# Step timetable of the pipelined GNN kernel: chunk sums, second-window adds, edge groups, residual loads and product shares moved to other steps

A Trainium2 kernel in Tile, reviewed for correctness before it was run.

## The reference

~~~python
import numpy as np
import jax
import jax.numpy as jnp
def _softmax(x, axis=-1):
    return jax.nn.softmax(x, axis=axis)
def _gelu(x):
    return jax.nn.gelu(x, approximate=True)
def _silu(x):
    return jax.nn.silu(x)
def _sigmoid(x):
    return jax.nn.sigmoid(x)
def _layernorm(x, axis=-1, eps=1e-05):
    m = jnp.mean(x, axis=axis, keepdims=True)
    v = jnp.var(x, axis=axis, keepdims=True)
    return (x - m) / jnp.sqrt(v + eps)
def _scatter_add(tgt, idx, src, axis=0):
    return tgt.at[idx].add(src)
def _segment_sum(src, seg, n):
    return jax.ops.segment_sum(src, seg, n)
kernel_name = 'mk_gnn_preln_d1_gnn_r8_1a4c0d'
def setup_inputs(seed: int=0):
    np.random.seed(seed)
    _w = jnp.asarray
    def _rec_inputs():
        import jax
        import jax.numpy as jnp
        _gk = jax.random.key(seed)
        x = -0.0005121 + 1.001 * jax.random.normal(jax.random.fold_in(_gk, 1), (6250, 64), jnp.float32)
        _s = jax.random.randint(jax.random.fold_in(_gk, 2), (100000,), 0, 6250, jnp.int32)
        _d = jax.random.randint(jax.random.fold_in(_gk, 3), (100000,), 0, 6250, jnp.int32)
        _loop = jnp.arange(6250, dtype=jnp.int32)
        src = jnp.concatenate([_s, _d, _loop])
        dst = jnp.concatenate([_d, _s, _loop])
        _o = jnp.argsort(dst, stable=True)
        src = src[_o]
        dst = dst[_o]
        edge_attr_64 = -8.16379e-05 + 0.999858 * jax.random.normal(jax.random.fold_in(_gk, 12), (206250, 64), jnp.float32)
        return (x, src, dst, edge_attr_64)
    x, src, dst, edge_attr_64 = _rec_inputs()
    def _L0_gnn_setup():
        import jax, jax.numpy as jnp
        import numpy as np
        N_NODES = 6250
        N_EDGES = 200000
        HID = 64
        key = jax.random.key(seed)
        ks = jax.random.split(key, 8)
        node_feat = jax.random.normal(ks[0], (N_NODES, HID), dtype=jnp.float32)
        edge_feat = jax.random.normal(ks[1], (N_EDGES, HID), dtype=jnp.float32)
        src = jax.random.randint(ks[2], (N_EDGES,), 0, N_NODES, dtype=jnp.int32)
        dst = jax.random.randint(ks[3], (N_EDGES,), 0, N_NODES, dtype=jnp.int32)
        s1 = 1.0 / np.sqrt(HID)
        s2 = 1.0 / np.sqrt(2 * HID)
        W1 = jax.random.uniform(ks[4], (HID, 2 * HID), jnp.float32, -s1, s1)
        b1 = jax.random.uniform(ks[5], (2 * HID,), jnp.float32, -s1, s1)
        W2 = jax.random.uniform(ks[6], (2 * HID, HID), jnp.float32, -s2, s2)
        b2 = jax.random.uniform(ks[7], (HID,), jnp.float32, -s2, s2)
        return {'node_feat': node_feat, 'edge_feat': edge_feat, 'src': src, 'dst': dst, 'W1': W1, 'b1': b1, 'W2': W2, 'b2': b2}
    _L0_gnn_all = _L0_gnn_setup()
    _L0_gnn_in = {k: v for k, v in _L0_gnn_all.items() if k in ('W1', 'b1', 'W2', 'b2')}
    del _L0_gnn_all
    return {'x': x, 'src': src, 'dst': dst, 'edge_attr_64': edge_attr_64, 'L0_gnn_W1': _L0_gnn_in['W1'], 'L0_gnn_b1': _L0_gnn_in['b1'], 'L0_gnn_W2': _L0_gnn_in['W2'], 'L0_gnn_b2': _L0_gnn_in['b2']}
def reference(x, src, dst, edge_attr_64, L0_gnn_W1, L0_gnn_b1, L0_gnn_W2, L0_gnn_b2):
    import jax
    import jax.numpy as jnp
    def _L0_gnn_ref(node_feat, edge_feat, src, dst, W1, b1, W2, b2):
        import jax, jax.numpy as jnp
        import numpy as np
        N_NODES = 6250
        N_EDGES = 200000
        HID = 64
        msg = node_feat[src] + edge_feat
        agg = jax.ops.segment_sum(msg, dst, num_segments=node_feat.shape[0])
        h = jax.nn.relu(agg @ W1 + b1)
        return h @ W2 + b2
    h = jnp.maximum(_layernorm(x, axis=-1), 0.0)
    x = x + _L0_gnn_ref(h, edge_attr_64, src, dst, L0_gnn_W1, L0_gnn_b1, L0_gnn_W2, L0_gnn_b2)
    return x
_drawn_inputs = setup_inputs
def setup_inputs(seed=0):
    import zlib
    import numpy as np
    out = dict(_drawn_inputs(seed))
    spreads = {}
    factors = {'L0_gnn_b1': 7.07, 'L0_gnn_b2': 3.761}
    for name, (base, spread) in spreads.items():
        noise = np.random.default_rng([zlib.crc32(name.encode()), seed]).standard_normal(out[name].shape)
        drawn = base * np.exp(spread * noise) if base else spread * noise
        out[name] = jnp.asarray(drawn.astype(out[name].dtype))
    for name, factor in factors.items():
        out[name] = (out[name] * factor).astype(out[name].dtype)
    return out
~~~

## The kernel before

This version passed the check below.

Parts that the change does not touch are left out, as marked.

~~~python
import math
from contextlib import ExitStack
import concourse.bass as bass
import concourse.tile as tile
from concourse import mybir
from concourse.bass import ds
from concourse.masks import make_identity
from concourse._compat import with_exitstack
F32 = mybir.dt.float32
BF16 = mybir.dt.bfloat16
I32 = mybir.dt.int32
I16 = mybir.dt.int16
U16 = mybir.dt.uint16
F8 = mybir.dt.float8e4
F32R = mybir.dt.float32r
AF = mybir.ActivationFunctionType
OP = mybir.AluOpType
AX = mybir.AxisListType
PSUM = bass.MemoryType.PSUM
P = 128
N = 6250
E = 206250
D = 64
HID = 128
EPS = 1e-5
NP = 126
J = 8
G = -(-E // (P * J))
GN = 256
GB = 2
W = 42
CN = 42
JQ = 4
JP = 3
CT = JQ * JP
CE = CT * P
CQ = JP * P
QS = (0, 9, 20, 24)
WQ = 18
QP = 32
assert WQ <= QP and JQ * QP == 128 and QS[-1] + WQ == CN
WR = 64
WR_BITS = 6
ACOLS = N + W + WR
GP = 24
GA = G - GP
EA = GA * P * J
JL = 4
assert (E - (G - 1) * P * J) <= P * JL and J % JL == 0
HI = 49
LO_BITS = 7
DST_BITS = 13
V = 3
SLOTS = 128
K = V * HI
NX = 14
BT = 84
BN = V * BT
NW = 22
SB = 3
ST = 6
STEPS = BT // ST
FRESH = 9
SC = ST * V
TURNS = (2, 8, 12)
TURN = ((0, "k"), (1, "0"), (2, "1"), (2, "v"), (3, "p"))
CHUNKS = ((7, 9), (10, 11), (13, 14))
TAKE = 1
PLACE = 3
GROUPS = (1, 10)
LAYERS = {10: 1, 13: 1}
LAST = 14
MORE = V * LAST
assert NW % 2 == 0 and MORE <= FRESH * SC
TILES = NW * BT + LAST
NWIN = TILES - NX
NS = NWIN * V
IC = -(-NWIN // P)
PC = -(-IC // 2)
FAR = 16383
NC = NS // CN
CV = CN // V
assert NC * CN == NS and BN % CN == 0 and CV * V == CN and NX == CV
RC = P // JQ
NT = -(-NC // RC)
L1 = 256
NR = GN * P * J // L1 // P
QA = 96
assert QA > GA // 2
DUMP = N + 2
A8 = 8
WS = 4
WL = 5
WE = 6
ONE = 0x38
MARK = 0x4300
EB = 36
HT = 18
R = 7 * EB
assert EB % HT == 0 and HT % ST == 0 and 32 * WS == P and 32 * WL >= K
HEAD_US = 1.7
STEP_US = 1.28
GATHER_US = 2.0
WORDS_US = 1.7
LAND_US = 4.0
NEED_P = N - 31 * GP - 6
OPENING_US = 8.0
@with_exitstack
def gnn_kernel(ctx: ExitStack, tc: tile.TileContext, x, src_t, dst_t, dst_g, edge, w1, b1, w2, b2, out):
    nc = tc.nc
    start = [b * BN - (NX * V if b > SB else 0) for b in range(NW + 1)] + [NS]
    while start[-1] < N:
        start.append(min(start[-1] + BN, N))
    NB = len(start) - 1
    pairs = [(start[b + 1] - start[b]) // 2 for b in range(NB)]
    assert max(pairs) == NP and 2 * sum(pairs) == N and start[NW] + MORE == NS
    def nodes(b):
        return start[b + 1] - start[b] + (MORE if b == NW - 1 else 0)
    def columns_of_block(b):
        return BN + (MORE if b == NW - 1 else 0)
    def block_of(n):
        b = min(n // STEPS, NW - 1)
        return b, n - b * STEPS
    consts = ctx.enter_context(tc.tile_pool(name="consts", bufs=1))
    dram = ctx.enter_context(tc.tile_pool(name="dram", bufs=1, space=bass.MemoryType.DRAM))
    ps = ctx.enter_context(tc.tile_pool(name="ps", bufs=2, space=PSUM))
    work = ctx.enter_context(tc.tile_pool(name="work", bufs=2))
    small = ctx.enter_context(tc.tile_pool(name="small", bufs=1))
    table = dram.tile([HI * P, D], F32, name="table")
    packed = dram.tile([QA * 2 * P * J, 1], I32, name="packed")
    agg = consts.tile([P, ACOLS], F32, name="sums")
    h2 = consts.tile([P, HI, 2 * D], F32R, name="h2")
    kq = consts.tile([P, 2, R, 2, 2], BF16, name="kq")
    kv = consts.tile([P, R, 2, 2], BF16, name="kv")
    late = ctx.enter_context(tc.tile_pool(name="late", bufs=1))
    pools = [tc.tile_pool(name=n, bufs=1, reuse_waits="tile") for n in ("lists", "other")]
# ... lines 137 to 139 left out
    firsts_i = small.tile([P, NR], I32, name="firsts_i")
    nc.sync.dma_start(firsts_i.unsqueeze(2), dst_g.rearrange("q h (r k) -> q (h r) k", k=L1)[:, :, 0:1])
    src = pr.tile([P, (GA + GA % 2) * J], I32, name="src")
    nc.scalar.dma_start(src, src_t[:, :(GA + GA % 2) * J])
    dstn = pr.tile([P, 2, P * J], I32, name="dstn")
    nc.sync.dma_start(dstn, dst_g)
    firstp_i = small.tile([1, GP + GA % 2], I32, name="firstp_i")
    nc.scalar.dma_start(firstp_i.rearrange("o (q h k) -> o q h k", h=2, k=1),
                        dst_g[GA // 2:G // 2, :, 0:1].unsqueeze(0))
    xl = consts.tile([P, HI, D], F32, tag="x", name="xl")
    nc.sync.dma_start(xl[:, :HI - 1, :], x[:N - N % P, :].rearrange("(h l) d -> l h d", l=P))
    nc.gpsimd.memset(xl[:, HI - 1, :], 0.0)
    nc.sync.dma_start(xl[:N % P, HI - 1, :], x[N - N % P:, :])
    zero = small.tile([P, 1], F32, name="zero")
    nc.vector.memset(zero, 0.0)
    starts = small.tile([1, NT * RC], F32, name="starts")
    nc.vector.memset(starts, 0.0)
    ones = consts.tile([P, P], F32, name="ones")
    nc.vector.memset(ones, 1.0)
    onesb = small.tile([P, P], BF16, name="onesb")
    nc.vector.memset(onesb, 1.0)
    minus = small.tile([P, P], BF16, name="minus")
    nc.vector.memset(minus, -1.0)
    ln_one = small.tile([P, 1], F32, name="ln_one")
    nc.vector.memset(ln_one, math.log(ONE) - P * math.log(256.0))
    root = small.tile([P, 1], F32, name="root")
    nc.scalar.activation(root, zero, AF.Sqrt)
    HW = V * P
    iota_hw = small.tile([P, IC + 1], F32, name="iota_hw")
    nc.gpsimd.iota(iota_hw, pattern=[[HW, IC + 1]], base=0, channel_multiplier=0,
                   allow_small_or_imprecise_dtypes=True)
    iota_v = pr.tile([P, P], F32, name="iota_v")
    nc.gpsimd.iota(iota_v, pattern=[[V, P]], base=-HW, channel_multiplier=0,
                   allow_small_or_imprecise_dtypes=True)
    nfirst = small.tile([P, IC], F32, name="nfirst")
    nc.gpsimd.iota(nfirst, pattern=[[HW, IC]], base=0, channel_multiplier=V,
                   allow_small_or_imprecise_dtypes=True)
    shift = consts.tile([P, 2 * P], F32, name="shift")
# ... lines 178 to 180 left out
    iota = consts.tile([P, WR], F32, name="iota")
    nc.gpsimd.iota(iota, pattern=[[1, WR]], base=0, channel_multiplier=0,
                   allow_small_or_imprecise_dtypes=True)
    iota_a = consts.tile([P, A8], BF16, name="iota_a")
    nc.gpsimd.iota(iota_a, pattern=[[4, A8]], base=P, channel_multiplier=0,
                   allow_small_or_imprecise_dtypes=True)
    iota_w = consts.tile([P, WE], BF16, name="iota_w")
    nc.gpsimd.iota(iota_w, pattern=[[1, WE]], base=P, channel_multiplier=0,
                   allow_small_or_imprecise_dtypes=True)
    edge_w = small.tile([P, 4], F32, name="edge_w")
    for k, of in enumerate((1.0 - W, 0.5, WQ - 0.5)):
        nc.gpsimd.memset(edge_w[:, k:k + 1], of)
    needed = small.tile([1, GP], F32, name="needed")
    nc.gpsimd.iota(needed, pattern=[[31, GP]], base=NEED_P, channel_multiplier=0,
                   allow_small_or_imprecise_dtypes=True)
    begins_i = pr.tile([P, NC], I32, name="begins_i")
    nc.gpsimd.iota(begins_i, pattern=[[CV, NC]], base=P, channel_multiplier=-1)
    row_e = small.tile([1, JQ], F32, name="row_e")
    nc.gpsimd.iota(row_e, pattern=[[CQ, JQ]], base=0, channel_multiplier=0, allow_small_or_imprecise_dtypes=True)
    row_n = small.tile([1, RC, JQ], F32, name="row_n")
# ... lines 201 to 203 left out
    iota_q = small.tile([P, CQ], I16, name="iota_q")
    nc.gpsimd.iota(iota_q, pattern=[[CN, CQ]], base=CN - 1, channel_multiplier=0)
    select = consts.tile([P, W], F32, name="select")
# ... lines 207 to 213 left out
    below = small.tile([P, P], BF16, name="below")
    nc.gpsimd.affine_select(below, onesb, pattern=[[1, P]], compare_op=OP.is_gt, fill=0.0,
                            base=0, channel_multiplier=-1)
    srcl = pr.tile([P, 2, P, J], I32, name="srcl")
    nc.vector.memset(srcl[64:96], FAR << DST_BITS)
    squares_at, rows_at, junk_at = 0, HI * D, ACOLS - L1 // 2
    stat_at = rows_at + 11 * L1
    assert stat_at + 4 * HI <= junk_at
    firsts = small.tile([P, NR], F32, name="firsts")
    nc.vector.tensor_copy(firsts, firsts_i)
    from_hw = pr.tile([P, NR, IC + 1], BF16, name="from_hw")
    nc.vector.tensor_tensor(from_hw, firsts.unsqueeze(2).to_broadcast([P, NR, IC + 1]),
                            iota_hw.unsqueeze(1).to_broadcast([P, NR, IC + 1]), op=OP.is_ge)
    n_hw = small.tile([P, NR], F32, name="n_hw")
    nc.vector.tensor_reduce(n_hw, from_hw, AX.X, OP.add)
    rest = small.tile([P, NR], F32, name="rest")
    nc.vector.scalar_tensor_tensor(rest, n_hw, -float(HW), firsts, op0=OP.mult, op1=OP.add)
    in_hw = pr.tile([P, NR, IC], BF16, name="in_hw")
    nc.vector.tensor_tensor(in_hw, from_hw[:, :, :IC], from_hw[:, :, 1:], op=OP.subtract)
    less = pr.tile([P, NR, P], BF16, tag="less", name="less")
    nc.vector.tensor_tensor(less, rest.unsqueeze(2).to_broadcast([P, NR, P]),
                            iota_v.unsqueeze(1).to_broadcast([P, NR, P]), op=OP.is_lt)
    pf = ps.tile([P, IC], F32, tag="po", name="pf", bufs=1)
# ... lines 237 to 239 left out
    row = small.tile([P, IC], F32, name="row")
    nc.vector.tensor_scalar(row, pf, float(P * NR - 1), 0.0, op0=OP.add, op1=OP.max)
    row_i = small.tile([P, IC], I32, name="row_i")
    nc.vector.tensor_copy(row_i, row)
    middle = small.tile([P, IC], F32, name="middle")
    nc.vector.tensor_scalar(middle, row, float(L1), float(L1 // 2), op0=OP.mult, op1=OP.add)
    nhalf = small.tile([P, IC], F32, name="nhalf")
# ... lines 247 to 250 left out
    first = small.tile([P, IC, 2], F32, name="first")
    first_i = small.tile([P, IC], I32, name="first_i")
    rows_of = {}
    def fetch_row(i):
        at = rows_at + i * L1 if i < 11 else squares_at + (i - 11) * L1
        rows_of[i] = agg[:, at:at + L1].bitcast(I32)
        gather(rows_of[i], dst_g.rearrange("q h (r k) -> (q h r) k", k=L1), row_i[:, i:i + 1])
# ... lines 258 to 266 left out
    rel = consts.tile([P, NT * RC, JQ, JP], BF16, name="rel")
    dst_p = consts.tile([P, GP, J], I32, name="dst_p")
    rel_p = dst_p.bitcast(F32)
    base_i = consts.tile([1, GP], I32, name="base_i")
    row2 = small.tile([P, GP], F32, name="row2")
    begins = small.tile([P, NC], F32, name="begins")
    starts_i = small.tile([1, NC], I32, name="starts_i")
    cols = small.tile([P, NT + 1], F32, name="cols")
    cols_i = small.tile([P, NT], I32, name="cols_i")
    known = {}
    def chunk_starts(c0, c1, tag="po", bufs=1):
        px = ps.tile([P, GN], F32, tag=tag, name="pstart", bufs=bufs)
# ... lines 279 to 288 left out
    def chunk_quarters(t0, t1):
        n = (t1 - t0) * RC
        assert n <= JP * RC
        quarters = late.tile([P, JP * RC, JQ], F32, tag="dstq", bufs=2, name="quarters")[0:1, :n]
# ... lines 293 to 295 left out
    def chunk_columns(t0, t1, tag="po", bufs=1):
        px = ps.tile([P, NT + 1], F32, tag=tag, name="pcols", bufs=bufs)
        quarters = known.pop(("q", t0))
        rows = [(t, quarters[:, (t - t0) * RC:(t - t0 + 1) * RC, :]) for t in range(t0, t1)]
        if t0 == 0:
            rows.append((NT, row_n))
        for t, of in rows:
            nc.tensor.matmul(px[:, t:t + 1], of.rearrange("o c q -> o (c q)"), ones[0:1, 0:1], start=True, stop=True)
# ... lines 304 to 312 left out
    def fetch_dst(t):
        dsts[t] = late.tile([P, CQ], I32, tag="dstq", bufs=2, name="dstq")
# ... lines 315 to 321 left out
    def chunk_turn(t):
        relq = known.pop(("n", t)).rearrange("r (p k) -> r k p", k=JP)
        pt = ps.tile([P, JP, P], F32, tag="po", name="pdst", bufs=1)
# ... lines 325 to 330 left out
    bank = ps.tile([P, 512], F32, name="bank", bufs=1)
    nc.vector.memset(bank, 0.0)
    units = []
    for b in range(NW):
        c0 = start[b] // CN
        c1 = c0 + nodes(b) // CN
        units += [(b, c, min(c1 - c, GB), i) for i, c in enumerate(range(c0, c1, GB))]
    assert sum(unit[2] for unit in units) == NC
    of_block = [[u for u, unit in enumerate(units) if unit[0] == b] for b in range(NW)]
    first_edges = {}
    def load_chunk(u, k):
# ... lines 342 to 344 left out
        if k == 0:
            first_edges[u] = nc.values_load_multi_w_load_instructions(
                starts_i[0:1, c:c + n], engines=[mybir.EngineType.SP], min_val=0, max_val=G * P * J - CE,
                skip_runtime_bounds_check_because="sums of edges before, at most that by a min")[1]
            feats[u] = {}
        if k < n:
            feats[u][k] = work.tile([P, CT, D], F32, name="feat", bufs=4)
# ... lines 352 to 358 left out
    def chunk_hot(u):
        _, c, n, _ = units[u]
        hot_of[u] = work.tile([P, GB, CT, WQ], F32, tag="hotf", name="hotf")
# ... lines 362 to 365 left out
    def chunk_sum(u, c):
        _, _, n, i = units[u]
        at = (i * GB + c) * D
        for k in range(JP):
            for q in range(JQ):
                j = q * JP + k
                nc.tensor.matmul(bank[q * QP:q * QP + WQ, at:at + D], hot_of[u][:, c, j, :], feats[u][c][:, j, :],
                                 start=(k == 0), stop=(k == JP - 1))
        for k in range(c, c + 1 if c < n - 1 else GB):
            load_chunk(u + 2, k)
    def take_sums(b):
        n = sum(units[u][2] for u in of_block[b]) * D
        by_node[b] = spare["by_node"]
        nc.scalar.activation(by_node[b][:, :n], bank[:, :n], AF.Copy)
    def ring_runs(b, a, z):
        if b % 2 == 0:
            return [(a, z, a)]
        own = FRESH * SC
        runs = [(0, own, BN), (own, BN, own), (BN, BN + MORE, own - MORE)]
        return [(max(a, u), min(z, v), c + max(a, u) - u) for u, v, c in runs if max(a, u) < min(z, v)]
# ... lines 386 to 397 left out
    def tiles_of(g):
        return J if g < G - 1 else JL
    to_add = []
    done_at = [0] * G
# ... lines 402 to 413 left out
    def sum_group(g, tiles):
# ... lines 415 to 422 left out
        nc.scalar.activation(sum_p, pa, AF.Copy)
        to_add.append((g, sum_p))
    def read_bases(g, n):
        got = nc.values_load_multi_w_load_instructions(
# ... lines 427 to 429 left out
    xh = xl
    stat = agg[:, stat_at:stat_at + 4 * HI].rearrange("p (k h) -> p k h", k=4)
    mean, var, rs, t = (stat[:, k, :] for k in range(4))
    thirds = [(0, 16), (16, 32), (32, HI)]
    squares = {}
    def wide(a, h0, h1):
# ... lines 436 to 480 left out
    for h in range(2):
        n = (GA + 1 - h) // 2
        pt = ps.tile([P, J, P], F32, tag="pc", name="psrc")
# ... lines 484 to 486 left out
    firstp = small.tile([1, GP], F32, name="firstp")
    nc.vector.tensor_copy(firstp, firstp_i[:, GA % 2:])
    pe = ps.tile([P, GP], F32, tag="po", name="pe", bufs=1)
# ... lines 490 to 498 left out
    identb = consts.tile([P, P], BF16, name="identb")
# ... lines 500 to 512 left out
    ring = ctx.enter_context(pools[1]).tile([P, HI, (STEPS + FRESH) * SC], F32R, name="ring")
    nc.vector.tensor_copy(identb, ident)
    w1s = consts.tile([P, HID], F32, name="w1s")
    nc.sync.dma_start(w1s[:D, :], w1)
    nc.sync.dma_start(w1s[D:, :], w1)
    w2s = consts.tile([HID, D], F32, name="w2s")
    nc.sync.dma_start(w2s, w2)
    b1s = consts.tile([HID, 1], F32, name="b1s")
    nc.sync.dma_start(b1s, b1.rearrange("(p o) -> p o", o=1))
    b2s = consts.tile([NP, D], F32, name="b2s")
    nc.sync.dma_start(b2s, b2.partition_broadcast(NP))
    src_p = consts.tile([P, GP * J], I32, name="src_p")
# ... lines 525 to 530 left out
    def table_rows(index, tmp):
        nc.vector.tensor_scalar(tmp, index, LO_BITS, None, op0=OP.logical_shift_right)
        nc.vector.tensor_scalar(index, index, P - 1, None, op0=OP.bitwise_and)
        nc.vector.scalar_tensor_tensor(index, index, float(HI), tmp, op0=OP.mult, op1=OP.add)
    def find_groups():
        nc.vector.tensor_scalar(base_i, row2[0:1, :], 0.0, float(N - 1), op0=OP.max, op1=OP.min)
        nc.vector.tensor_tensor(rel_p, dst_p, row2.unsqueeze(2).to_broadcast([P, GP, J]), op=OP.subtract)
    inside = small.tile([P, PC + 1], F32, name="inside")
    nc.vector.memset(inside, 0.0)
    words_of = {}
    def fetch_words(i0, n, p, index):
        words_of[i0] = late.tile([P, 2, SLOTS], I32, name="words", bufs=2)
# ... lines 543 to 548 left out
    def unpack(i0, n, p, base, checked):
        words = words_of.pop(i0)[:p, :n]
        code = late.tile([P, 3, 2, 2, SLOTS], I16, name="code")
        both = code[:p, 0, :, :n]
        low = words.bitcast(I16).rearrange("p i (s o) -> p i s o", o=2)[..., 0]
        node = late.tile([P, 2, SLOTS], I32, name="node")[:p, :n]
        near = late.tile([P, 2, SLOTS], I16, name="near")[:p, :n]
        upper = late.tile([P, 2, SLOTS], I16, name="upper")[:p, :n]
# ... lines 557 to 561 left out
        def offsets():
            for i in range(n):
                nc.vector.tensor_scalar(near[:, i], node[:, i], base[:, i:i + 1], float(V + 1),
                                        op0=OP.subtract, op1=OP.min)
            nc.vector.tensor_scalar(near, near, -1.0, float(HI), op0=OP.max, op1=OP.mult)
        def columns_of():
            nc.vector.tensor_tensor(both[:, 1], near, upper, op=OP.add)
# ... lines 569 to 578 left out
    def turn_keys(i, p):
        code = unpacked[i]
        pk = ps.tile([P, 512], F32, tag="pv", name="pk").rearrange("s (q i k) -> s q i k", q=2, k=2)
# ... lines 582 to 585 left out
    def turn_values(i, p):
        code = unpacked.pop(i)
        pw = ps.tile([P, 512], F32, tag="po", name="pw", bufs=1)[:, :2 * P].rearrange("s (i k) -> s i k", k=2)
# ... lines 589 to 597 left out
    def key_copies(i, q, cols):
        pk = turned["k", i] if q == 0 else turned.pop(("k", i))
        for a, n, at in in_ring(cols):
            nc.scalar.activation(
# ... lines 602 to 617 left out
    def unpack_pair(i0):
        n = min(2, IC - i0)
        return unpack(i0, n, P, nfirst[:, i0:i0 + n], min(P, NWIN - i0 * P) if n == 1 else P)
    SX = (SB + 1) * BT - NX
    def columns(i):
        a, z = i * P, min(i * P + P, NWIN)
        mid = min(max(SX, a), z)
        return [(u - a, v - a, u + o) for u, v, o in ((a, mid, 0), (mid, z, NX)) if u < v]
    second_n = consts.tile([1, NX], I32, name="second_n")
    second_b = small.tile([NX, 1], F32, name="second_b")
    flags = {}
    def second_flags():
        ends = small.tile([P, IC + 1], F32, name="ends")
        nc.vector.memset(ends[:, IC:], float(EA))
        nc.vector.tensor_scalar(ends[:, :IC], first[:, :, 0], float(EA), None, op0=OP.min)
        pn = ps.tile([P, IC], F32, tag="po", name="pnext", bufs=1)
        nc.tensor.matmul(pn, shift[:, P:], ends[:, :IC], start=True, stop=False)
        nc.tensor.matmul(pn, shift[:, :P], ends[:, 1:], start=False, stop=True)
        flag = small.tile([P, IC], BF16, name="flag")
        nc.vector.scalar_tensor_tensor(flag, pn, -float(SLOTS), ends[:, :IC], op0=OP.add, op1=OP.is_gt)
        flags["ends"], flags["flag"] = ends, flag
    def second_ranks():
        flag, ends = flags["flag"], flags["ends"]
        prk = ps.tile([P, IC], F32, tag="po", name="prk", bufs=1)
# ... lines 642 to 645 left out
        fl = small.tile([P, 4, IC], F32, name="fl")
# ... lines 647 to 652 left out
        pick = late.tile([P, IC, NX], F32, tag="part", name="pick")
        nc.vector.tensor_tensor(pick, rank.unsqueeze(2).to_broadcast([P, IC, NX]),
                                iota[:, 1:NX + 1].unsqueeze(1).to_broadcast([P, IC, NX]), op=OP.is_equal)
        flags["pick"], flags["of"], flags["one"] = pick, of, one
    def second_words():
        pick, of, one = flags["pick"], flags["of"], flags["one"]
        pxn = ps.tile([P, 2 + NX], F32, tag="po", name="pxn", bufs=1)
        px, pn = pxn[:, :2], pxn[:, 2:]
        for i in range(IC):
            nc.tensor.matmul(px[:NX, :], pick[:, i, :], of[:, i, :], start=(i == 0), stop=(i == IC - 1))
        for i in range(IC):
            nc.tensor.matmul(pn[:1, :], one[:, i:i + 1], pick[:, i, :], start=(i == 0), stop=(i == IC - 1))
        second_i = small.tile([NX, 1], I32, name="second_i")
        nc.vector.tensor_copy(second_i, px[:NX, 1:2])
        nc.vector.tensor_scalar(second_b, px[:NX, 0:1], float(V), None, op0=OP.subtract)
        nc.vector.tensor_scalar(second_n, pn[:1, :], float(DUMP), float(DUMP), op0=OP.add, op1=OP.min)
        queue.insert(0, (WORDS_US / 2, lambda: fetch_words(2 * PC, 1, NX, [second_i[:, :]])))
    RP = 4
    bad = small.tile([P, 2 + 2 * RP], F32, name="bad")
    sums_of = small.tile([P, 3], F32, name="sums_of")
    found = small.tile([1, 5], F32, name="found")
    def outside(k):
        over = ps.tile([P, 512], F32, tag="po", name="over", bufs=1)[:, :GP * J]
        nc.scalar.activation(over, rel_p.rearrange("p g j -> p (g j)"), AF.Relu, scale=1.0 if k else -1.0,
                             bias=edge_w[:, 0:1] if k else 0.0, accum_out=bad[:, k:k + 1])
    def inside_rel(n):
        part, k = divmod(n, 2)
        m = NC * CT // RP
        a = rel[:, :NC].rearrange("p c q k -> p (c q k)")[:, part * m:(part + 1) * m]
        over = ps.tile([P, 512], F32, tag="po", name="over", bufs=1)[:, :m]
        nc.scalar.activation(over, a, AF.Sign, scale=-1.0 if k else 1.0, bias=edge_w[:, 1 + k:2 + k],
                             accum_out=bad[:, 2 + n:3 + n])
    def limits():
# ... lines 686 to 690 left out
        pb = ps.tile([P, 3], F32, tag="po", name="pb", bufs=1)
        nc.tensor.matmul(pb, ones, sums_of, start=True, stop=True)
        known["b"] = pb
    odd_i = small.tile([1, 1], I32, name="odd_i")
# ... lines 695 to 702 left out
    NSTEP = -(-TILES // ST)
    codes = {}
    hots = {}
    AHEAD = 2
    def encode(k):
        c, n = k * EB % R, min(EB, TILES - k * EB)
        at = work.tile([P, EB, 2, A8], BF16, name="at", bufs=1)
        of = work.tile([P, EB, 2, WE], BF16, name="of", bufs=1)
# ... lines 711 to 720 left out
    def rows_of_tiles(j):
# ... lines 722 to 724 left out
        o, n = j * HT % EB, min(HT, TILES - j * HT)
        hot = work.tile([P, HT, (WS + WL) * A8], I32, name="hot")
        for k, c, m in ((0, 0, WS), (1, WS * A8, WL)):
            nc.vector.tensor_tensor(
                hot[:, :n, c:c + m * A8].rearrange("s i (w a) -> s i w a", a=A8),
                at[:, o:o + n, k].unsqueeze(2).to_broadcast([P, n, m, A8]),
                of[:, o:o + n, k, :m].unsqueeze(3).to_broadcast([P, n, m, A8]), op=OP.mult)
        hots[j] = hot.bitcast(F8)
    def count(n):
        t0, m = n * ST, min(ST, TILES - n * ST)
        hot = hots[t0 // HT]
        pc = ps.tile([P, 2, 512], F32, tag="pc", name="pc")
        for j in range(m):
            k, q = divmod(j, ST // 2)
            i = t0 % HT + j
            nc.tensor.matmul(pc[:, k, q * K:(q + 1) * K], hot[:, i, :P], hot[:, i, P:P + K],
                             start=True, stop=True)
        b, s = block_of(n)
        (_, _, c), = ring_runs(b, s * SC, s * SC + m * V)
        to = ring[:, :, c:c + m * V]
        if m == ST:
            nc.scalar.activation(to.rearrange("p h (k m) -> p h k m", k=2),
                                 pc[:, :, :ST // 2 * K].rearrange("p k (m h) -> p h k m", h=HI), AF.Copy)
        else:
            assert m <= ST // 2
            nc.scalar.activation(to, pc[:, 0, :m * K].rearrange("p (m h) -> p h m", h=HI), AF.Copy)
    def products(b, a, z):
        if a == 0:
            pvs[b] = ps.tile([P, 512], F32, tag="pv", name="pv")[:, :columns_of_block(b)]
        c = ring_from(b)
        for h in range(a, z):
            nc.tensor.matmul(pvs[b], h2[:, h, :], ring[:, h, c:c + columns_of_block(b)], start=(h == 0), stop=(h == HI - 1))
    after = consts.tile([P, HI * D], F32, tag="x", name="after")
    XB = 4
    spare = {}
    at = [0]
    def cut(n):
        at[0] += n
        assert at[0] <= HI * D
        return after[:, at[0] - n:at[0]]
    kept = [(b, min(b + XB, NW), b // XB % 2) for b in range(0, NW, XB)] + [(NW, NB, 2)]
    xs = [cut(n * 2 * D)[:NP].rearrange("p (b k d) -> p b k d", b=n, k=2) for n in (XB, XB, NB - NW)]
    xs_of = {b: xs[slot][:, b - b0] for b0, b1, slot in kept for b in range(b0, b1)}
    hids = [cut(BN)]
    spare["sum_p"] = cut(GB * W).rearrange("p (b w) -> p b w", b=GB)
    spare["by_node"] = cut(columns_of_block(NW - 1) // CN * D)
    tail = spare["by_node"][:, 3 * GB * D:3 * GB * D + NX * V]
    assert 3 * GB * D + NX * V <= columns_of_block(NW - 1) // CN * D
    hids.append(spare["by_node"][:, :BN])
    hots_p = [cut(J * W) for _ in range(GB)]
    hids.append(hots_p[0][:, :BN])
    spare["hotp"] = [a.rearrange("p (j w) -> p j w", j=J) for a in hots_p]
    SECONDS = [(SB + 1) * STEPS + FRESH + 8 + k for k in range(-(-NX // 2))]
    def add_products(b):
        pv = pvs.pop(b)
        n = nodes(b)
        for a, z, c in at_columns(b, 0, n):
            to = agg[:, start[b] + a:start[b] + z]
            nc.vector.tensor_tensor(to, to, pv[:, c:c + z - a], op=OP.add)
        if b == SB:
            for a, z, c in at_columns(b, n, n + NX * V):
                nc.vector.tensor_copy(tail[:, a - n:z - n], pv[:, c:c + z - a])
    def add_seconds(k):
        n = min(2, NX - k)
        node = nc.values_load_multi_w_load_instructions(
            second_n[0:1, k:k + n], engines=[mybir.EngineType.DVE], min_val=0, max_val=DUMP,
            skip_runtime_bounds_check_because="sums of a node's number and 0, at most DUMP by a min")[1]
        for j in range(n):
            to = agg[:, ds(node[j], V)]
            nc.vector.tensor_tensor(to, to, tail[:, (k + j) * V:(k + j + 1) * V], op=OP.add)
    def residual(g):
        b0, b1, slot = kept[g]
        b = b0
        while b < b1:
            z = b + 1
            while z < b1 and pairs[z] == pairs[b]:
                z += 1
            to = xs[slot][:, b - b0:z - b0]
            if pairs[b] < NP:
                nc.vector.memset(to[pairs[b] // 64 * 64:], 0.0)
            nc.sync.dma_start(to[:pairs[b]], x[start[b]:start[z], :].rearrange("(b p k) d -> p b k d", p=pairs[b], k=2))
            b = z
    def add_b2(g):
        b0, b1, slot = kept[g]
        n = 2 * (b1 - b0)
        to = xs[slot][:, :b1 - b0].rearrange("p b k d -> p (b k) d")
        nc.vector.tensor_tensor(to, to, b2s.unsqueeze(1).to_broadcast([NP, n, D]), op=OP.add)
    outs = {}
    def mlp_hidden(b, k=0):
        n = start[b + 1] - start[b]
        made[b >= NW] = start[b + 1]
        ph = ps.tile([P, BN], F32, tag="pc" if k else "po", name="ph", bufs=2 if k else 1)
        nc.tensor.matmul(ph[:, :n], w1s, agg[:, start[b]:start[b + 1]], start=True, stop=True)
        outs[b] = hids[k]
        nc.scalar.activation(outs[b][:, :n], ph[:, :n], AF.Relu, bias=b1s)
    def mlp_product(b, k=0):
        hid = outs[b]
        po = ps.tile([P, 2, D], F32, tag="pc" if k else "po", name="po", bufs=2 if k else 1)
        for k in range(2):
            nc.tensor.matmul(po[:pairs[b], k, :], hid[:, k:2 * pairs[b]:2], w2s, start=True, stop=True)
        outs[b] = po
    def mlp_add(b):
        y = xs_of[b][:pairs[b]]
        nc.vector.tensor_tensor(y, outs.pop(b)[:pairs[b]], y, op=OP.add)
    def mlp_store(b):
        nc.sync.dma_start(out[start[b]:start[b + 1], :].rearrange("(p k) d -> p k d", k=2), xs_of[b][:pairs[b]])
    parts_of = {}
    def load_h(g):
        parts_of[g] = work.tile([P, J, D], F32, name="pfeat", bufs=4)
# ... lines 834 to 840 left out
    def fetch_h(g):
        if g not in parts_of:
            load_h(g)
        for j in range(tiles_of(g)):
            queue.append((GATHER_US, lambda j=j: gather(
                parts_of[g][:, j, :], table[:, :], src_p[:, (g - GA) * J + j:(g - GA) * J + j + 1], OP.add)))
        queue.append((0.0, lambda: fetched.setdefault(g, pool[0])))
    fetched = {}
    def pool_until(us):
# ... lines 850 to 859 left out
    for g in range(GA, GA + 2):
        load_h(g)
    for i in range(11, IC):
        fetch_row(i)
    place(6, 3)
    chunk_starts(0, 2 * RC, "pc", 2)
    src_hi = late.tile([P, GP * J], I32, tag="part", name="src_hi")
    table_rows(src_p, src_hi)
    for f in unpack_pair(0):
        f()
    chunk_rows(0, 2 * RC)
    load(0)
    chunk_quarters(0, 2)
    chunk_columns(0, 2, "pc", 2)
    turn(0, P, columns(0))
    seek(9, 3)
    norm_scale()
    chunk_index(0, 2)
    fetch_dst(0)
    fetch_pair(2)
    for k in range(3):
        norm_h(k)
    load(1)
    for g in range(GA + 2, GA + 4):
        load_h(g)
    encode(0)
    rows_of_tiles(0)
    before = {
        1: [lambda: seek(12, 3), lambda: chunk_nodes(0)],
        2: [lambda: [fetch_h(g) for g in range(GA, GA + 4)], lambda: chunk_turn(0)],
        3: [lambda: place(9, 3)],
        5: [lambda: place(12, 3)],
        7: [lambda: split_upper(0), lambda: split_upper(1)],
        8: [lambda: split_lower(0), lambda: split_lower(1)],
        9: [lambda: split_upper(2)],
        10: [lambda: split_lower(2)],
        12: [find_groups],
        13: [second_flags],
        15: [second_ranks],
        17: [second_words],
        87: [lambda: chunk_starts(2 * RC, NC)],
        89: [lambda: chunk_rows(2 * RC, NC)],
        90: [lambda: chunk_quarters(2, NT)],
        93: [lambda: chunk_columns(2, NT)],
        95: [lambda: chunk_index(2, NT)],
        100: [lambda: outside(0), lambda: outside(1)],
        (NW - 1) * STEPS + 8: [limits],
        (NW - 1) * STEPS + 9: [limits_found],
    }
    for k in range(4):
        before.setdefault(11 + k, []).append(lambda k=k: clear(k, 4))
    for n in range(2 * RP):
        before.setdefault(104 + 14 * n, []).append(lambda n=n: inside_rel(n))
    def deadline(c):
        return c // EB * EB // ST - EB // ST + AHEAD - 1
    turns = {}
    tops = {}
    def encoded(n):
        return ((n - AHEAD) * ST // EB + 2) * EB
    def unpack_later(n, f):
        fs = []
        before.setdefault(n, []).append(lambda: fs.extend(f()))
        for k in range(4):
            before.setdefault(n + k, []).append(lambda k=k: fs[k]())
    def turn_later(n, i, p, cols):
        for k, f in TURN:
            (turns if f in "kv" else tops).setdefault(n + k, []).append(
                {"k": lambda: turn_keys(i, p), "v": lambda: turn_values(i, p), "0": lambda: key_copies(i, 0, cols),
                 "1": lambda: key_copies(i, 1, cols), "p": lambda: value_powers(i, cols)}[f])
    for i in range(1, IC):
        c0, c1 = columns(i)[0][2], columns(i)[-1][2] + columns(i)[-1][1] - columns(i)[-1][0]
        n = min((n for n in range(deadline(c0) + 1 - TURN[-1][0]) if n % STEPS in TURNS and c1 - R <= encoded(n)),
                key=lambda n: (TURNS.index(n % STEPS), -n))
        if i > 1 and i % 2 == 0:
            before.setdefault(max(n - 20, 3), []).append(lambda i=i: i > 2 and queue.insert(
                0, (WORDS_US * 2, lambda: fetch_pair(i))))
            unpack_later(n - 4, lambda i=i: unpack_pair(i))
        assert n <= (NW - 1) * STEPS + 7
        turn_later(n, i, P, columns(i))
    n = 23
    assert n + TURN[-1][0] <= deadline(SX)
    unpack_later(n - 4, lambda: unpack(2 * PC, 1, NX, second_b, NX))
    turn_later(n, 2 * PC, NX, [(0, NX, SX)])
    for t in range(1, NT):
        n = 18 if t == 1 else 88 + 4 * t
        before.setdefault(n, []).append(lambda t=t: queue.insert(0, (GATHER_US, lambda: fetch_dst(t))))
        n = 33 if t == 1 else n + 14
        before.setdefault(n, []).append(lambda t=t: chunk_nodes(t))
        before.setdefault(n + 2, []).append(lambda t=t: chunk_turn(t))
    def clock(n):
        return n * HEAD_US if n < STEPS else STEPS * HEAD_US + (n - STEPS) * STEP_US
    for g in range(len(kept)):
        n = 40 + 4 * g if g < 2 else 60 if kept[g][2] == 2 else (XB * g - 1) * STEPS + 8
        before.setdefault(n, []).append(lambda g=g: residual(g))
        before.setdefault(min(n + 12, NSTEP - 1), []).append(lambda g=g: add_b2(g))
    ready = []
    queued = set()
    later = {}
    def at_step(step, f, *a):
        later.setdefault(step, []).append(lambda: f(*a))
    def mlp(m, n, late):
        for k, f in zip((0, late, late + 1, late + 2), (mlp_hidden, mlp_product, mlp_add, mlp_store)):
            at_step(n + k, f, m)
    for b in range(NW):
        n = b * STEPS
        for u, at_c in zip(of_block[b], CHUNKS if b < NW - 1 else ((5, 6), (8, 9), (11, 12), (14,))):
            at_step(n + at_c[0] - 2, chunk_hot, u)
            for c in range(units[u][2]):
                at_step(n + at_c[c], chunk_sum, u, c)
        if b < NW - 1:
            at_step(n + STEPS + TAKE, take_sums, b)
            for u in of_block[b]:
                at_step(n + STEPS + PLACE, chunk_place, u)
    h_next = GA
    def add_later(n):
        upto = h_next
        def f():
            add_sums()
            for m in range(NW + 1, NB):
                if (start[m + 1] + 30) * (E / N) <= upto * P * J and m not in queued:
                    queued.add(m)
                    ready.append(m)
        at_step(n, f)
    PART = [0, 0, 6, 10, 16, 23, 30, 36, 43, HI]
    assert len(PART) == FRESH + 1
    for n in range(NSTEP):
        b, s = block_of(n)
        for f in tops.get(n, []) + before.get(n, []):
            f()
        count(n)
        if n % (HT // ST) == 0:
            rows_of_tiles(n // (HT // ST) + 1)
        if n % (EB // ST) == AHEAD and n // (EB // ST) * EB + EB < TILES:
            encode(n // (EB // ST) + 1)
        if b and 1 <= s < FRESH:
            products(b - 1, PART[s], PART[s + 1])
        if b and s == FRESH:
            add_products(b - 1)
            if b - 1 > SB:
                ready.append(b - 1)
        if n in SECONDS:
            k = SECONDS.index(n)
            add_seconds(2 * k)
            if 2 * k + 2 >= NX:
                ready[:0] = range(SB + 1)
        if s in LAYERS and ready:
            mlp(ready.pop(0), n, LAYERS[s])
        for f in later.pop(n, []) + turns.pop(n, []):
            f()
        if n >= 3:
            if s in GROUPS and h_next < G and fetched.get(h_next, 1e9) + LAND_US <= clock(n + 2):
                group_hot(h_next)
                at_step(n + 2, features_h, h_next)
                h_next += 1
                add_later(n + 5)
            if n == 3:
                pool[0] = clock(n - 1) + OPENING_US
            pool_until(clock(n) + LAND_US)
    pool_until(2 * NSTEP * STEP_US)
    for n in sorted(later):
        for f in later[n]:
            f()
    add_sums()
    b = NW - 1
    take_sums(b)
    ends = [m for m in range(NW + 1, NB) if m not in queued and
            (start[m + 1] + 30) * (E / N) <= h_next * P * J] + ready
    queued.update(ends)
    at = 0
    pieces = []
    for u in of_block[b]:
        pieces.append(lambda u=u: chunk_place(u))
    for m in ends:
        pieces += [lambda f=f, m=m: f(m) for f in (mlp_hidden, mlp_product)]
        pieces.append(lambda m=m: [mlp_add(m), mlp_store(m)])
    for f in pieces:
        products(b, at, min(at + 4, 44))
# ... lines 1037 to 1039 left out
    while h_next < G:
        group_hot(h_next)
        features_h(h_next)
        h_next += 1
    products(b, 44, HI)
    add_products(b)
    add_sums()
    last = [b] + [m for m in range(NW, NB) if m not in queued]
    assert len(last) <= 3
    for k, m in enumerate(last):
# ... lines 1050 to 1059 left out
    with tc.If(odd > 0):
        nc.vector.memset(agg, 0.0)
        firsts_of = work.tile([P, G], F32, tag="hot", name="firsts_of")
        bases_of = work.tile([1, G], I32, tag="hot", name="bases_of")
        top = small.tile([P, 2, 2], F32, name="top")
        dst4 = [work.tile([P, P * J // 2], I32, tag="feat", bufs=4, name="dst4") for _ in range(4)]
        for k in range(4):
            nc.sync.dma_start(dst4[k], dst_g[:, k // 2, k % 2 * (P * J // 2):(k % 2 + 1) * (P * J // 2)])
        wides = [work.tile([1, G], dt, tag="hotf", name="wides") for dt in (F32, I32)]
        for which in (OP.min, OP.max):
# ... lines 1070 to 1072 left out
            diag2 = work.tile([P, P, 2], F32, tag="pfeat", bufs=4, name="diag2")
            nc.vector.tensor_tensor(diag2, ident.unsqueeze(2).to_broadcast([P, P, 2]),
                                    top[:, :, 0].unsqueeze(1).to_broadcast([P, P, 2]), op=OP.mult)
            pe2 = ps.tile([P, GN], F32, tag="po", name="pe2", bufs=1)
# ... lines 1077 to 1083 left out
        with tc.For_i(0, G, 1) as g:
            feat = work.tile([P, J, D], F32, tag="pfeat", bufs=4, name="feat2")
            hsrc = work.tile([P, J, D], F32, tag="pfeat", bufs=4, name="hsrc")
# ... lines 1087 to 1089 left out
            index = work.tile([P, J], I32, name="index", bufs=1)
            nc.sync.dma_start(index, src_t[:, ds(g * J, J)])
            index_hi = work.tile([P, J], I32, name="index_hi", bufs=1)
            table_rows(index, index_hi)
            dst_1 = work.tile([P, J], I32, name="dst_1", bufs=1)
            nc.sync.dma_start(dst_1, dst_t[:, ds(g * J, J)])
            left = work.tile([P, J], F32, name="left", bufs=1)
# ... lines 1097 to 1102 left out
            with tc.For_i(0, more, 1) as w:
                hot = work.tile([P, J, WR], F32, tag="pfeat", bufs=4, name="hotr")
# ... lines 1105 to 1107 left out
                pr2 = ps.tile([D, WR], F32, tag="po", name="pr2", bufs=1)
# ... lines 1109 to 1113 left out
        for b in range(NB):
            for g in range(len(kept)):
                if kept[g][0] == b:
                    residual(g)
                    add_b2(g)
            for f in (mlp_hidden, mlp_product, mlp_add, mlp_store):
                f(b)
def kernel(x, src, dst, edge_attr_64, L0_gnn_W1, L0_gnn_b1, L0_gnn_W2, L0_gnn_b2):
# ... lines 1122 to 1145 left out
    args = [nc.dram_tensor(f"in_{k}", a.shape, mybir.dt.from_np(a.dtype), kind="ExternalInput").ap()
            for k, a in arrays.items()]
    args.append(nc.dram_tensor("out_y", (N, D), F32, kind="ExternalOutput").ap())
# ... lines 1149 to 1153 left out
~~~

## The change

The change evens out the load on the engines over the 14 steps of a block. Both chunks of a unit are summed in one step, the bank is copied out one step earlier, and the second-window adds come every fourth step instead of every step. Edge groups start at steps 1 and 7 of a block. The node-index turns, range checks, product shares and the residual load of the last four blocks move to quieter steps. The arithmetic and the buffers stay as they were.

~~~diff
--- before.py
+++ after.py
@@ -63,12 +63,14 @@
 FRESH = 9
 SC = ST * V
 TURNS = (2, 8, 12)
 TURN = ((0, "k"), (1, "0"), (2, "1"), (2, "v"), (3, "p"))
-CHUNKS = ((7, 9), (10, 11), (13, 14))
-TAKE = 1
+CHUNKS = ((3, 3), (9, 9), (12, 12))
+FIRST_CHUNKS = ((7, 7), (10, 10), (13, 13))
+LAST_CHUNKS = ((3, 3), (7, 7), (10, 10), (13,))
+TAKE = 0
 PLACE = 3
-GROUPS = (1, 10)
+GROUPS = (1, 7)
 LAYERS = {10: 1, 13: 1}
 LAST = 14
 MORE = V * LAST
 assert NW % 2 == 0 and MORE <= FRESH * SC
@@ -773,9 +775,9 @@
     hids.append(spare["by_node"][:, :BN])
     hots_p = [cut(J * W) for _ in range(GB)]
     hids.append(hots_p[0][:, :BN])
     spare["hotp"] = [a.rearrange("p (j w) -> p j w", j=J) for a in hots_p]
-    SECONDS = [(SB + 1) * STEPS + FRESH + 8 + k for k in range(-(-NX // 2))]
+    SECONDS = [(SB + 1) * STEPS + FRESH + 1 + 4 * k for k in range(-(-NX // 2))]
     def add_products(b):
         pv = pvs.pop(b)
         n = nodes(b)
         for a, z, c in at_columns(b, 0, n):
@@ -908,9 +910,9 @@
     }
     for k in range(4):
         before.setdefault(11 + k, []).append(lambda k=k: clear(k, 4))
     for n in range(2 * RP):
-        before.setdefault(104 + 14 * n, []).append(lambda n=n: inside_rel(n))
+        before.setdefault(106 + 14 * n, []).append(lambda n=n: inside_rel(n))
     def deadline(c):
         return c // EB * EB // ST - EB // ST + AHEAD - 1
     turns = {}
     tops = {}
@@ -942,15 +944,15 @@
     turn_later(n, 2 * PC, NX, [(0, NX, SX)])
     for t in range(1, NT):
         n = 18 if t == 1 else 88 + 4 * t
         before.setdefault(n, []).append(lambda t=t: queue.insert(0, (GATHER_US, lambda: fetch_dst(t))))
-        n = 33 if t == 1 else n + 14
+        n = 33 if t == 1 else 87 + 14 * t
         before.setdefault(n, []).append(lambda t=t: chunk_nodes(t))
-        before.setdefault(n + 2, []).append(lambda t=t: chunk_turn(t))
+        before.setdefault(n + 2 + (t > 1), []).append(lambda t=t: chunk_turn(t))
     def clock(n):
         return n * HEAD_US if n < STEPS else STEPS * HEAD_US + (n - STEPS) * STEP_US
     for g in range(len(kept)):
-        n = 40 + 4 * g if g < 2 else 60 if kept[g][2] == 2 else (XB * g - 1) * STEPS + 8
+        n = 40 + 4 * g if g < 2 else 162 if kept[g][2] == 2 else (XB * g - 1) * STEPS + 8
         before.setdefault(n, []).append(lambda g=g: residual(g))
         before.setdefault(min(n + 12, NSTEP - 1), []).append(lambda g=g: add_b2(g))
     ready = []
     queued = set()
@@ -961,9 +963,9 @@
         for k, f in zip((0, late, late + 1, late + 2), (mlp_hidden, mlp_product, mlp_add, mlp_store)):
             at_step(n + k, f, m)
     for b in range(NW):
         n = b * STEPS
-        for u, at_c in zip(of_block[b], CHUNKS if b < NW - 1 else ((5, 6), (8, 9), (11, 12), (14,))):
+        for u, at_c in zip(of_block[b], FIRST_CHUNKS if b == 0 else CHUNKS if b < NW - 1 else LAST_CHUNKS):
             at_step(n + at_c[0] - 2, chunk_hot, u)
             for c in range(units[u][2]):
                 at_step(n + at_c[c], chunk_sum, u, c)
         if b < NW - 1:
@@ -979,9 +981,9 @@
                 if (start[m + 1] + 30) * (E / N) <= upto * P * J and m not in queued:
                     queued.add(m)
                     ready.append(m)
         at_step(n, f)
-    PART = [0, 0, 6, 10, 16, 23, 30, 36, 43, HI]
+    PART = [0, 0, 8, 16, 16, 23, 30, 37, 44, HI]
     assert len(PART) == FRESH + 1
     for n in range(NSTEP):
         b, s = block_of(n)
         for f in tops.get(n, []) + before.get(n, []):
~~~

## The check

The check is the build for the chip, then a run in the instruction-level simulator with its race detector on. The run must end, and the outputs must be finite and agree with the reference within bounds. The ways it can end:

A. it passes
B. a data race: two accesses to the same memory (SBUF, PSUM or DRAM) that nothing orders, a PSUM bank conflict among them
C. a semaphore race: a wait that different increments can meet, or an increment or clear that is not ordered with a wait and can change what the wait sees
D. deadlock or hang: instructions wait on each other for ever, whether the build finds the cycle, the simulator stops, or the run times out
E. NaN or inf turns up in an output or on the way
F. wrong values: finite, but they differ from the reference by more than the check allows
G. a read of memory that was never written or still holds another tile's data, or an access out of bounds
H. the build refuses the kernel: no space, an operand or instruction that the hardware rules do not allow, or a check of the builder such as low-precision accumulation
I. the chip stops the program with an error

## The review, before the run

The buffers keep their sizes, so the risk is program order. Tile orders each access after the earlier conflicting ones in the trace, so a use traced too early or too late gets the wrong contents and no race.

**Last residual slot (least trust).** `xs[2]` holds x for blocks 22 to 25. Its load moves from step 60 to 162, and `add_b2` from 72 to 174. `mlp_add(23)` reads it once block 23 enters `ready`, which needs `(5796 + 30) * 33 = 192258 <= upto * 1024`. That means upto 188, or ten groups.

- The pool model starts at 11.4 us. Ten groups of eight gathers cost 160 us.
- Insertions before the tenth group ends are second words 0.85, `fetch_dst` four times 2.0, and `fetch_pair` at steps 52, 94 and 136 at 3.4 each. Together they are 19.05 us.
- Group 187 is therefore fetched at about 190.45 us. The test `fetched + LAND_US <= clock(n + 2)` first holds at n = 146.
- With `GROUPS = (1, 7)` it is taken at 147. `add_later` runs at 152 and appends block 23.
- `ready` is otherwise empty after block 9 is taken at 150, so block 23's hidden layer is traced at 153 and `mlp_add(23)` at 155.

That is seven steps before `residual(6)`. `after` shares tag `"x"` with `xl`, and this part of `after` has no writer yet, so the vector add reads bytes left by `xl`. The simulator refuses such a read.

The slack is about 2 us, and the body of `pool_until` is not shown. If group 187 slips to step 155, block 23 is added at 166. It is then stored before `add_b2` at 174, which gives finite wrong output.

**Blocks 2 and 3 in `xs[0]`.** `SECONDS` is now 66, 70, ..., 90; before, it ended at 79. `ready[:0] = range(SB + 1)` therefore happens at step 90.

- Blocks 0 and 1 are taken at 94 and 97, and blocks 2 and 3 at 108 and 111.
- `residual(2)` is still at `(8 - 1) * 14 + 8 = 106` and loads blocks 8 to 11 into the same slot.
- `mlp_add(2)` at 110 then adds to x of block 10, and the store sends that to block 2's rows. Blocks 10 and 11 are spoiled as well.
- In the old timetable blocks 2 and 3 were added at 96 and 99, before 106.

This is finite and wrong for four blocks whatever the pool does, but it shows only in the final comparison. A refused read stops the run earlier.

**Second windows against block 4.** Block 4 is taken at step 80, while pairs k = 4 to 6 are added at 82, 86 and 90. This matters only with nine or more overfull windows. About four are expected, so the data probably hides it.

**Checked and found safe.**
- `bank`: `take_sums` at step 0 of the next block comes after the last sum (step 12 or 13) and before the next first sum at 3. Each chunk's accumulation closes before the next opens in its quadrant. By the Trainium skill's "PSUM — Partial Sum Buffer", a first matmul clears the written bits and not the data, so finished columns survive.
- `hotf`: at most two units are live (hot at 1, 7, 10; sums at 3, 9, 12).
- `feat`: four tiles for two units, reloaded at each `chunk_sum`.
- `rel`: turns 2, 3 and 4 at 118, 132 and 146 precede the first hot uses at 150 and 225, and the range checks from 134, 162 and 190.
- `dstq`: the third late fetch waits for `chunk_turn(2)` at 118, which does not depend on it, so there is no cycle.
- `tail`: it starts at column 384 of `by_node`; six chunks fill exactly 384.
- `PART`: it runs from 0 to 49 without a gap; the empty share at step 3 is harmless.
- `po`: no moved user forms a cycle with `mlp_product` and `mlp_add`.
- Group order: needed nodes 5810 and 6058 stay above 5796 and 6048.
- No new shape, dtype or operand appears.

Chances: A 4%, B 2%, C 1%, D 3%, E 2%, F 29%, G 55%, H 3%, I 1%.

Forecast: G.

## The result

The version read memory that it had not written, or went out of bounds.

~~~text
RuntimeError: Attempt to read data for sbuf tensor after_328 (id: 73) accessed memory that's potentially conflicting with
  - xl_91 (line 151, id: 14)
~~~

## The repair

A later version passed the same check. Against the failing version:

~~~diff
--- before.py
+++ after.py
@@ -58,25 +58,26 @@
 BN = V * BT
 NW = 22
 SB = 3
 ST = 6
 STEPS = BT // ST
 FRESH = 9
 SC = ST * V
 TURNS = (2, 8, 12)
 TURN = ((0, "k"), (1, "0"), (2, "1"), (2, "v"), (3, "p"))
-CHUNKS = ((3, 3), (9, 9), (12, 12))
+PART = (0, 0, 8, 16, 16, 23, 30, 37, 44, HI)
+CHUNKS = ((3, 3), (9, 9), (11, 13))
 FIRST_CHUNKS = ((7, 7), (10, 10), (13, 13))
 LAST_CHUNKS = ((3, 3), (7, 7), (10, 10), (13,))
 TAKE = 0
 PLACE = 3
 GROUPS = (1, 7)
-LAYERS = {10: 1, 13: 1}
+LAYERS = {10: 2, 6: 1}
 LAST = 14
 MORE = V * LAST
 assert NW % 2 == 0 and MORE <= FRESH * SC
 TILES = NW * BT + LAST
 NWIN = TILES - NX
 NS = NWIN * V
 IC = -(-NWIN // P)
 PC = -(-IC // 2)
 FAR = 16383
@@ -790,51 +791,57 @@
         n = min(2, NX - k)
         node = nc.values_load_multi_w_load_instructions(
             second_n[0:1, k:k + n], engines=[mybir.EngineType.DVE], min_val=0, max_val=DUMP,
             skip_runtime_bounds_check_because="sums of a node's number and 0, at most DUMP by a min")[1]
         for j in range(n):
             to = agg[:, ds(node[j], V)]
             nc.vector.tensor_tensor(to, to, tail[:, (k + j) * V:(k + j + 1) * V], op=OP.add)
     def residual(g):
         b0, b1, slot = kept[g]
+        assert all(b in stored for k in range(g) if kept[k][2] == slot for b in range(*kept[k][:2]))
         b = b0
         while b < b1:
             z = b + 1
             while z < b1 and pairs[z] == pairs[b]:
                 z += 1
             to = xs[slot][:, b - b0:z - b0]
             if pairs[b] < NP:
                 nc.vector.memset(to[pairs[b] // 64 * 64:], 0.0)
             nc.sync.dma_start(to[:pairs[b]], x[start[b]:start[z], :].rearrange("(b p k) d -> p b k d", p=pairs[b], k=2))
             b = z
     def add_b2(g):
         b0, b1, slot = kept[g]
         n = 2 * (b1 - b0)
+        biased.update(range(b0, b1))
         to = xs[slot][:, :b1 - b0].rearrange("p b k d -> p (b k) d")
         nc.vector.tensor_tensor(to, to, b2s.unsqueeze(1).to_broadcast([NP, n, D]), op=OP.add)
     outs = {}
+    stored = set()
+    biased = set()
     def mlp_hidden(b, k=0):
         n = start[b + 1] - start[b]
         made[b >= NW] = start[b + 1]
         ph = ps.tile([P, BN], F32, tag="pc" if k else "po", name="ph", bufs=2 if k else 1)
         nc.tensor.matmul(ph[:, :n], w1s, agg[:, start[b]:start[b + 1]], start=True, stop=True)
         outs[b] = hids[k]
         nc.scalar.activation(outs[b][:, :n], ph[:, :n], AF.Relu, bias=b1s)
     def mlp_product(b, k=0):
         hid = outs[b]
         po = ps.tile([P, 2, D], F32, tag="pc" if k else "po", name="po", bufs=2 if k else 1)
         for k in range(2):
             nc.tensor.matmul(po[:pairs[b], k, :], hid[:, k:2 * pairs[b]:2], w2s, start=True, stop=True)
         outs[b] = po
     def mlp_add(b):
+        assert b in biased
         y = xs_of[b][:pairs[b]]
         nc.vector.tensor_tensor(y, outs.pop(b)[:pairs[b]], y, op=OP.add)
     def mlp_store(b):
+        stored.add(b)
         nc.sync.dma_start(out[start[b]:start[b + 1], :].rearrange("(p k) d -> p k d", k=2), xs_of[b][:pairs[b]])
     parts_of = {}
     def load_h(g):
         parts_of[g] = work.tile([P, J, D], F32, name="pfeat", bufs=4)
         n = tiles_of(g)
         rows = edge[g * P * J:g * P * J + P * n, :].rearrange("(p e j) d -> e p (j d)", e=J // n, j=n)
         for e in range(J // n):
             nc.sync.dma_start(parts_of[g][e * P * n // J:(e + 1) * P * n // J, :n].rearrange("p j d -> p (j d)"),
                               rows[e])
@@ -937,27 +944,27 @@
                 0, (WORDS_US * 2, lambda: fetch_pair(i))))
             unpack_later(n - 4, lambda i=i: unpack_pair(i))
         assert n <= (NW - 1) * STEPS + 7
         turn_later(n, i, P, columns(i))
     n = 23
     assert n + TURN[-1][0] <= deadline(SX)
     unpack_later(n - 4, lambda: unpack(2 * PC, 1, NX, second_b, NX))
     turn_later(n, 2 * PC, NX, [(0, NX, SX)])
     for t in range(1, NT):
-        n = 18 if t == 1 else 88 + 4 * t
+        n = 18 if t == 1 else 78 + 14 * t
         before.setdefault(n, []).append(lambda t=t: queue.insert(0, (GATHER_US, lambda: fetch_dst(t))))
         n = 33 if t == 1 else 87 + 14 * t
         before.setdefault(n, []).append(lambda t=t: chunk_nodes(t))
         before.setdefault(n + 2 + (t > 1), []).append(lambda t=t: chunk_turn(t))
     def clock(n):
         return n * HEAD_US if n < STEPS else STEPS * HEAD_US + (n - STEPS) * STEP_US
     for g in range(len(kept)):
-        n = 40 + 4 * g if g < 2 else 162 if kept[g][2] == 2 else (XB * g - 1) * STEPS + 8
+        n = 40 + 4 * g if g < 2 else 94 if kept[g][2] == 2 else XB * g * STEPS + 8
         before.setdefault(n, []).append(lambda g=g: residual(g))
         before.setdefault(min(n + 12, NSTEP - 1), []).append(lambda g=g: add_b2(g))
     ready = []
     queued = set()
     later = {}
     def at_step(step, f, *a):
         later.setdefault(step, []).append(lambda: f(*a))
     def mlp(m, n, late):
         for k, f in zip((0, late, late + 1, late + 2), (mlp_hidden, mlp_product, mlp_add, mlp_store)):
@@ -976,19 +983,18 @@
     def add_later(n):
         upto = h_next
         def f():
             add_sums()
             for m in range(NW + 1, NB):
                 if (start[m + 1] + 30) * (E / N) <= upto * P * J and m not in queued:
                     queued.add(m)
                     ready.append(m)
         at_step(n, f)
-    PART = [0, 0, 8, 16, 16, 23, 30, 37, 44, HI]
     assert len(PART) == FRESH + 1
     for n in range(NSTEP):
         b, s = block_of(n)
         for f in tops.get(n, []) + before.get(n, []):
             f()
         count(n)
         if n % (HT // ST) == 0:
             rows_of_tiles(n // (HT // ST) + 1)
         if n % (EB // ST) == AHEAD and n // (EB // ST) * EB + EB < TILES:
@@ -1036,18 +1042,19 @@
         pieces.append(lambda m=m: [mlp_add(m), mlp_store(m)])
     for f in pieces:
         products(b, at, min(at + 4, 44))
         at = min(at + 4, 44)
         f()
     products(b, at, 44)
     while h_next < G:
         group_hot(h_next)
         features_h(h_next)
+        add_sums()
         h_next += 1
     products(b, 44, HI)
     add_products(b)
     add_sums()
     last = [b] + [m for m in range(NW, NB) if m not in queued]
     assert len(last) <= 3
     for k, m in enumerate(last):
         mlp_hidden(m, k)
     for k, m in enumerate(last):
~~~

## Which parts matter

Each of these was run through the same check:

- the repair without its part at lines 73 to 799 (from `LAYERS = {10: 1, 13: 1}`) of the failing version: passed the check
- only the part of the repair at lines 946 to 954 (from `n = 18 if t == 1 else 88 + 4 * t`) of the failing version: gave wrong values ("output 0 (6250, 64): relative error 5.748e-02 (under 2e-2 is asked for); farthest at (6201, 60): -0.018684402108192444 for 14.203238487243652")
- the repair without its part at lines 829 to 832 (from `y = xs_of[b][:pairs[b]]`) of the failing version: was refused by the build ("AssertionError:  /   line 1157, in kernel: gnn_kernel(tc, *args) /   line 994, in gnn_kernel: f()")
- the repair without its part at lines 946 to 954 (from `n = 18 if t == 1 else 88 + 4 * t`) of the failing version: was refused by the build ("AssertionError:  /   line 1159, in kernel: gnn_kernel(tc, *args) /   line 996, in gnn_kernel: f()")
- the repair without its part at lines 985 to 1045 (from `PART = [0, 0, 8, 16, 16, 23, 30, 37, 44, HI]`) of the failing version: gave wrong values ("output 0 (6250, 64): relative error 5.748e-02 (under 2e-2 is asked for); farthest at (6201, 60): -0.018684402108192444 for 14.203238487243652")
- only the part of the repair at lines 67 to 67 (from `CHUNKS = ((3, 3), (9, 9), (12, 12))`) of the failing version: read memory that it had not written, or went out of bounds, as before

## Why

The fault is the new load step of the last residual slot:

`n = 40 + 4 * g if g < 2 else 162 if kept[g][2] == 2 else (XB * g - 1) * STEPS + 8`

`xs[2]`, the part of `after` that holds x for blocks 22 to 25, is now first written by `residual(6)` at step 162, where it was step 60. Its reader `mlp_add(23)` has no step of its own. Block 23 enters `ready` when enough edge groups are done: `(5796 + 30) * 33 = 192258 <= upto * 1024` first holds at upto = 188, ten groups. With gathers at `GATHER_US` each from 11.4 us, plus about 19 us of queue insertions, group 187 is taken at step 147. `add_later` then runs at 152, `mlp_hidden(23)` at 153 and `mlp_add(23)` at 155. That add is traced seven steps before the load. `after` shares tag `"x"` with `xl`, and this part of it has no earlier writer, so the add reads bytes that still belong to `xl`. The message names exactly that pair. It names no instruction, and the body of `pool_until` is left out, so the step numbers are counted on the visible constants.

The runs place the cure in lines 946 to 954. That part alone ends the refused read and leaves wrong values. It has two lines. The `fetch_dst` line touches no byte of `after`. The residual line loads slot 2 at 94 and adds b2 at 106, well before 155. This is a cure.

The same line cures a second fault. `SECONDS` now ends at step 90, so blocks 2 and 3 are taken at 108 and 111, after `residual(2)` at 106 has put blocks 8 to 11 into their slot. The repair without lines 946 to 954 shows it. The traceback's line 996 is the `f()` of the `tops`/`before` loop, and by count the first residual that reuses a slot is `residual(2)`. So the new assert in `residual` fired; with the repaired `LAYERS`, blocks 2 and 3 are taken at 104 and 108 and are still unstored at 106.

A third fault stays hidden until the read is gone. With only lines 946 to 954, and with all but lines 985 to 1045, the same error appears at (6201, 60). In that last part `PART` only moves, with the same values, so `add_sums()` in the `while h_next < G` loop decides. `spare["sum_p"]` holds `GB` = 2 sums. On the same gather model, with three later `fetch_pair` insertions, `GROUPS = (1, 10)` takes group 199 at step 304 and leaves two groups for the tail. `GROUPS = (1, 7)` misses it at 301 and leaves three: 199, 200 and 201. The third sum would then replace the first before it is added. Group 199 covers about nodes 6175 to 6206, which fits node 6201. Most of the body of `sum_group` is left out, so the turn of the two slots is inferred.

`LAYERS` and the assert in `residual` (lines 73 to 799) are not needed, since the repair passes without them. The part at lines 829 to 832 is bookkeeping; without it `stored` stays empty, so the assert in `residual` must fire. That refusal says nothing of the fault. `CHUNKS` alone leaves the read as before. The smallest repair that the code and the runs point to is the residual line plus `add_sums()` in the tail; that pair alone was not run, nor was the residual line apart from the `fetch_dst` line.

## On a chip

On a chip no checker would refuse the read: `mlp_add(23)` would add whatever `xl` left in those bytes, and `mlp_store(23)`, traced before the load, would write finite wrong rows for block 23. Blocks 2 and 3 and the lost tail sum would be wrong there too. This rests on the code and its counted order; no chip run is shown.

## The review in hindsight

The review was right in letter and place. What decided it was following block 23 from the `add_later` condition through the gather times to `mlp_add(23)` at 155, and setting that against `residual(6)` at 162. Its second finding, blocks 2 and 3 against `residual(2)` at 106, is borne out by the assert that fired in the repair without lines 946 to 954.

There is one real flaw. It missed the third fault. Beyond the step of group 187, its only check of the edge groups was "Group order: needed nodes 5810 and 6058 stay above 5796 and 6048"; it never carried its gather model to the end of the loop. With its own figures and the three later `fetch_pair` insertions at 3.4 us each, group 199 is fetched at about 392.65 us, and 396.65 exceeds `clock(303)` = 393.72. Three groups therefore remain for a tail loop that has no `add_sums()`, while `spare["sum_p"] = cut(GB * W)` has room for two. Those lines were in view; the bodies of `features_h` and `add_sums` and most of `sum_group` were not.

## What to carry to other kernels

When a change moves work to other steps of a hand-written timetable, list for each shared slot the step of its load, of every read and of the next load, including readers whose step comes from a queue. A reader that a condition releases can overtake a writer that was only moved later. Carry the same count into the code after the loop: a slower schedule can leave more items there than its buffers hold. One refused read can hide further faults, as the wrong values behind this one show.
